# A change to a kernel

A Trainium2 kernel in raw Bass. Each change is traced through the code before it is run; then its result is given, and at the end why.

## The inputs

From the reference program:

~~~python
kernel_name = 'mk_adaln_d1_jaxref_r8_0d29f3'
_drawn_inputs = setup_inputs
def setup_inputs(seed: int=0):
    np.random.seed(seed)
    _w = jnp.asarray
    def _L0_attn_setup():
        import jax, jax.numpy as jnp
        import numpy as np
        EPS = 1.1920929e-07
        def _rms(x):
            return x * jax.lax.rsqrt(jnp.mean(x * x, axis=-1, keepdims=True) + EPS)
        key = jax.random.key(seed)
        k0, k1, k2, k3 = jax.random.split(key, 4)
        B, S, D, DFF = (4, 256, 256, 1024)
        x = jax.random.normal(k0, (B, S, D), dtype=jnp.float32)
        w_qkv = jax.random.normal(k1, (3 * D, D), dtype=jnp.float32) * 0.02
        w_swiglu = jax.random.normal(k2, (2 * DFF, D), dtype=jnp.float32) * 0.02
        w_out = jax.random.normal(k3, (D, DFF), dtype=jnp.float32) * 0.02
        return {'x': x, 'w_qkv': w_qkv, 'w_swiglu': w_swiglu, 'w_out': w_out}
    _L0_attn_in = _L0_attn_setup()
    def _L0_ffn_setup():
        import jax, jax.numpy as jnp
        import numpy as np
        DIM_IN = 256
        DIM_HIDDEN = 1024
        key = jax.random.key(seed)
        k_x, k_g, k_u, k_d = jax.random.split(key, 4)
        s_in = 1.0 / np.sqrt(DIM_IN)
        s_hid = 1.0 / np.sqrt(DIM_HIDDEN)
        x = jax.random.normal(k_x, (4, 256, DIM_IN), dtype=jnp.float32)
        w_gate = jax.random.uniform(k_g, (DIM_HIDDEN, DIM_IN), jnp.float32, -s_in, s_in)
        w_up = jax.random.uniform(k_u, (DIM_HIDDEN, DIM_IN), jnp.float32, -s_in, s_in)
        w_down = jax.random.uniform(k_d, (DIM_IN, DIM_HIDDEN), jnp.float32, -s_hid, s_hid)
        return {'x': x, 'w_gate': w_gate, 'w_up': w_up, 'w_down': w_down}
    _L0_ffn_in = _L0_ffn_setup()
    _L0_c = _w((lambda *s: np.random.randn(*s).astype(np.float32) * 0.05)(1, 256))
    _L0_wmod = _w((lambda *s: np.random.randn(*s).astype(np.float32) * 0.05)(256, 6 * 256) * 256 ** (-0.5))
    _d = {'L0_attn_x': _L0_attn_in['x'], 'L0_attn_w_qkv': _L0_attn_in['w_qkv'], 'L0_attn_w_swiglu': _L0_attn_in['w_swiglu'], 'L0_attn_w_out': _L0_attn_in['w_out'], 'L0_ffn_w_gate': _L0_ffn_in['w_gate'], 'L0_ffn_w_up': _L0_ffn_in['w_up'], 'L0_ffn_w_down': _L0_ffn_in['w_down'], 'L0_c': _L0_c, 'L0_wmod': _L0_wmod}
    _x0 = _d['L0_attn_x']
    _d['L0_attn_x'] = jax.random.normal(jax.random.fold_in(jax.random.key(seed), 1), (1, 2048, 256), dtype=_x0.dtype)
    del _x0
    return _d
def setup_inputs(seed=0):
    import zlib
    import numpy as np
    out = dict(_drawn_inputs(seed))
    spreads = {}
    factors = {'L0_attn_w_qkv': 8.0,
     'L0_attn_w_swiglu': 8.0,
     'L0_attn_w_out': 8.0,
     'L0_ffn_w_gate': 8.0,
     'L0_ffn_w_up': 8.0,
     'L0_ffn_w_down': 8.0}
    for name, (base, spread) in spreads.items():
        noise = np.random.default_rng([zlib.crc32(name.encode()), seed]).standard_normal(out[name].shape)
        drawn = base * np.exp(spread * noise) if base else spread * noise
        out[name] = jnp.asarray(drawn.astype(out[name].dtype))
    for name, factor in factors.items():
        out[name] = (out[name] * factor).astype(out[name].dtype)
    return out
~~~

## The kernel

This version passes the check below. Parts that the changes do not touch are left out, as marked.

~~~python
import concourse.bass as bass
from concourse import mybir
from contextlib import ExitStack
P = 128
S, D, F = 2048, 256, 1024
CH = 512
NC = S // CH
TT = CH // P
KD = D // P
J = F // P
LN_EPS = 1e-05
RMS_EPS = 1.1920929e-07
CUM_EPS = 1e-06
GATE_MIN = 0.25
MIX, FFN = 0, 1
BLOCKS = [(MIX, 0)]
for _c in range(NC - 1):
    BLOCKS += [(MIX, _c + 1), (FFN, _c)]
BLOCKS.append((FFN, NC - 1))
NB = len(BLOCKS)
LAG = 2
HS_SLOTS = LAG + 1
PROJECT_IN = {1: 2, 3: 3}
SCAN_IN = {0: 1, 2: 2, 4: 3}
SCAN_AT = {0: 2, 2: 1, 4: 1}
TRANSIT = [(w, 0) for w in "hqkvs"] + [(w, 1) for w in "hqkvs"]
for _b in range(1, NB + 1):
    _mix = BLOCKS[_b - 1][0] == MIX
    if _b in PROJECT_IN:
        TRANSIT += [("back", _b - 1)] + [(w, PROJECT_IN[_b]) for w in "hqk"]
        TRANSIT += [("x", BLOCKS[_b - 1][1])] * _mix + [("v", PROJECT_IN[_b])]
    else:
        TRANSIT += [("s", SCAN_IN.get(_b))] * (_b in SCAN_IN) + [("back", _b - 1)]
        TRANSIT += [("x", BLOCKS[_b - 1][1])] * _mix
def turn(what, which):
    return TRANSIT.index((what, which))
def adaln_kernel(nc, x_d, c_d, wmod_d, wqkv_d, wmix_up_d, wmix_out_d, wffn_up_d, wffn_down_d, out_d):
    f32, f32r = mybir.dt.float32, mybir.dt.float32r
    ACT, ALU = mybir.ActivationFunctionType, mybir.AluOpType
    ctx = ExitStack()
    with ctx:
# ... lines 42 to 53 left out
        def split_pair(name, shape):
            hi = place(name + "_hi", shape, f32r)
            lo = place(name + "_lo", shape, f32r)
            return hi, lo, place(name + "_raw", shape, f32, offset=names[name + "_lo"])
# ... lines 58 to 66 left out
        out_fm = place("out_fm", [P, KD, CH], f32)
# ... lines 68 to 71 left out
        q_fm, k_fm, v_fm = (place(n, [P, KD, CH], f32) for n in ("q_fm", "k_fm", "v_fm"))
        sq_q = place("sq_q", [P, KD, CH], f32, offset=names["hs_tok"])
# ... lines 74 to 81 left out
        mod_scale, mod_shift, gate_tok = (place(n, [P, D], f32) for n in ("mod_scale", "mod_shift", "gate_tok"))
# ... lines 83 to 102 left out
        def pb(name):
            return ctx.enter_context(nc.psum_tensor(name, [P, CH], f32))
        gate_ps = [pb(f"gate_ps{n}") for n in range(2)]
# ... lines 106 to 108 left out
        r_q = sq_q[:, 0, :]
        def k_squares(c):
            return sq_k0 if c == 0 else sq_k
        def sem(name):
            return ctx.enter_context(nc.semaphore(name))
# ... lines 114 to 119 left out
        mod_ps_ok, mod_ok, cols_ok = sem("mod_ps_ok"), sem("mod_ok"), sem("cols_ok")
# ... lines 121 to 125 left out
        resid_ok = sem("resid_ok")
        tr_full = [sem(f"tr_full{n}") for n in range(2)]
        tr_free = [sem(f"tr_free{n}") for n in range(2)]
        h_hi_ok, h_lo_ok = sem("h_hi_ok"), sem("h_lo_ok")
        sq_ok, ss_ok, qkv_ok = sem("sq_ok"), sem("ss_ok"), sem("qkv_ok")
        rk_ok, rq_ok, kn_ok, qn_ok, w_ok, e_ok = (sem(n) for n in ("rk_ok", "rq_ok", "kn_ok", "qn_ok", "w_ok", "e_ok"))
        recip_ok, y_ok, y_hi_ok, y_lo_ok = (sem(n) for n in ("recip_ok", "y_ok", "y_hi_ok", "y_lo_ok"))
        gate_full, up_full, silu_ok, hid_ok, hid_hi_ok, hid_lo_ok, down_done = (
            sem(n) for n in ("gate_full", "up_full", "silu_ok", "hid_ok", "hid_hi_ok", "hid_lo_ok", "down_done"))
        out_taken, x2_ok, stats2_ok, rstd2_ok = sem("out_taken"), sem("x2_ok"), sem("stats2_ok"), sem("rstd2_ok")
        x2_fm_ok, x2_hi_ok, x2_lo_ok = sem("x2_fm_ok"), sem("x2_hi_ok"), sem("x2_lo_ok")
        final_ok, stored = sem("final_ok"), sem("stored")
        def sums_of_squares(engine, wait_ge, link, c):
            for n, (what, sq) in enumerate((("q", sq_q), ("k", k_squares(c)))):
                for f in range(KD):
                    wait_ge(tr_free[f], turn(what, c) + 1)
                if c >= 1:
                    wait_ge(tr_full[n], turn("s", c - 1) + 1)
                link(engine.tensor_tensor(sq[:, 0, :], sq[:, 0, :], sq[:, 1, :], ALU.add))
                link(engine.tensor_scalar(ss_hi[:, n, :], sq[:, 0, :], 1.0, 0.0, ALU.mult, ALU.add))
                engine.tensor_tensor(ss_lo[:, n, :], sq[:, 0, :], ss_hi[:, n, :].bitcast(f32), ALU.subtract).then_inc(ss_ok, 1)
        def y_of(engine, wait_ge, c):
            for f in range(KD):
                wait_ge(recip_ok, KD * c + f + 1)
                engine.tensor_tensor(v_fm[:, f, :], v_fm[:, f, :], q_fm[:, f, :], ALU.mult).then_inc(y_ok, 1)
            for f in range(KD):
                wait_ge(y_hi_ok, KD * c + f + 1)
                engine.tensor_tensor(y_lo[:, f, :], v_fm[:, f, :], y_hi[:, f, :].bitcast(f32), ALU.subtract).then_inc(y_lo_ok, 1)
        block = ctx.enter_context(nc.Block())
        @block.sync
        def _(sp):
# ... lines 157 to 163 left out
            for n in range(2):
                sp.dma_start(up_raw[MIX][:, n * half:(n + 1) * half], wmix_up_d[:, n * half:(n + 1) * half]).then_inc(up_in[MIX], 16)
            sp.dma_start(down_raw[MIX][:, :, :], wmix_out_d).then_inc(down_in[MIX], 16)
            sp.dma_start(tok[:, 1], tok_v[:, 1]).then_inc(tok_in[1], 16)
            for n in range(2):
# ... lines 169 to 173 left out
            for c in range(NC):
                for f in range(2):
                    sp.wait_ge(tr_free[f], turn("back", BLOCKS.index((FFN, c))) + 1)
                    sp.dma_start(out_v[:, c, 2 * f:2 * f + 2], tok[:, c, 2 * f:2 * f + 2]).then_inc(stored, 16)
            sp.wait_ge(stored, 16 * 2 * NC)
        @block.tensor
        def _(pe):
            def modulation():
                pe.wait_ge(wide_ok, KD)
                pe.wait_ge(wmod_in[0], 16)
                for k in range(KD):
                    last = nc.tensor.matmul(gate_ps[0][:, :], silu_c_wide[:, k, :], wmod[:, k, 0:2 * D], start=k == 0, stop=k == KD - 1)
                last.then_inc(mod_ps_ok, 1)
            def modulation_rest():
                pe.wait_ge(wmod_in[1], 16)
                for k in range(KD):
                    last = nc.tensor.matmul(gate_ps[1][:, 0:D], silu_c_wide[:, k, :], wmod[:, k, 2 * D:3 * D], start=k == 0, stop=k == KD - 1)
                last.then_inc(mod_ps_ok, 1)
                for m in range(2, 6):
                    for f in range(KD):
                        for k in range(KD):
                            col = m * D + f * P
                            last = nc.tensor.matmul(up_ps[0][:, m * KD + f:m * KD + f + 1], wmod[:, k, col:col + P],
                                                    silu_c[:, k:k + 1], start=k == 0, stop=k == KD - 1)
                last.then_inc(mod_ps_ok, 1)
            def transit_transpose(what, which, src):
                n = turn(what, which)
                for f in range(KD):
                    if n >= 1:
                        pe.wait_ge(tr_free[f], n)
                    for t in range(TT):
                        last = nc.tensor.transpose(tr_ps[f][:, t * P:(t + 1) * P], src[:, t, f * P:(f + 1) * P], ident[:, :])
                    last.then_inc(tr_full[f], 1)
            def transit_h(c):
                pe.wait_ge(hs_ok, c + 1)
                transit_transpose("h", c, hs_tok)
            def transit_x(c):
                pe.wait_ge(x2_ok, c + 1)
                transit_transpose("x", c, x2_tok)
            def transit_back(b):
                n = turn("back", b)
                pe.wait_ge(out_taken, KD * (b + 1))
                for g in range(2):
                    pe.wait_ge(tr_free[g], n)
                    for u in range(2):
                        for f in range(KD):
                            col = (u * KD + f) * P
                            tt = 2 * g + u
                            last = nc.tensor.transpose(tr_ps[g][:, col:col + P], out_fm[:, f, tt * P:(tt + 1) * P], ident[:, :])
                    last.then_inc(tr_full[g], 1)
            def project(what, c):
                part = "qkv".index(what)
                n = turn(what, c)
                if what == "q":
                    for f in range(KD):
                        pe.wait_ge(tr_free[f], turn("h", c) + 1)
                if c == 0:
                    pe.wait_ge(wqkv_lo_ok, part + 1)
                for f in range(KD):
                    pe.wait_ge(tr_free[f], n)
                    cols_f = slice(f * P, (f + 1) * P)
                    for k in range(KD):
                        nc.tensor.matmul(tr_ps[f][:, :], wqkv_hi[:, part, k, cols_f], h_hi[:, k, :], start=k == 0, stop=False)
                        nc.tensor.matmul(tr_ps[f][:, :], wqkv_hi[:, part, k, cols_f], h_lo[:, k, :], start=False, stop=False)
                        last = nc.tensor.matmul(tr_ps[f][:, :], wqkv_lo[:, part, k, cols_f], h_hi[:, k, :], start=False, stop=k == KD - 1)
                    last.then_inc(tr_full[f], 1)
            def sums(c):
                n = turn("s", c)
                for f in range(2):
                    pe.wait_ge(ss_ok, 2 * c + f + 1)
                    pe.wait_ge(tr_free[f], n)
                    nc.tensor.matmul(tr_ps[f][:, :], ones_r[:, :], ss_hi[:, f, :], start=True, stop=False)
                    nc.tensor.matmul(tr_ps[f][:, :], ones_r[:, :], ss_lo[:, f, :], start=False, stop=True).then_inc(tr_full[f], 1)
# ... lines 247 to 263 left out
            def down_tile(t):
                b, j = divmod(t, J)
                layer, c = BLOCKS[b]
                pe.wait_ge(hid_lo_ok, t + 1)
                if c == 0:
                    pe.wait_ge(w_lo_ok[layer], 2 * j + 2)
                if j == 0 and b >= 1:
                    pe.wait_ge(out_taken, KD * b)
                hi, lo = down_hi[layer], down_lo[layer]
                s = t % HS_SLOTS
                for f in range(KD):
                    cols_f = slice(f * P, (f + 1) * P)
                    nc.tensor.matmul(out_ps[f][:, :], hi[:, j, cols_f], hid_hi[:, s, :], start=j == 0, stop=False)
                    nc.tensor.matmul(out_ps[f][:, :], hi[:, j, cols_f], hid_lo[:, s, :], start=False, stop=False)
                    last = nc.tensor.matmul(out_ps[f][:, :], lo[:, j, cols_f], hid_hi[:, s, :], start=False, stop=j == J - 1)
                last.then_inc(down_done, 1)
            modulation()
            modulation_rest()
            pe.wait_ge(ident_ok, 1)
            transit_h(0)
            pe.wait_ge(ones_ok, 1)
            for what in "qkv":
                project(what, 0)
            sums(0)
            transit_h(1)
            pe.wait_ge(cols_ok, 1)
            for t in range(NB * J):
                b, j = divmod(t, J)
                hidden_tile(t)
                if t >= LAG:
                    down_tile(t - LAG)
                if b == 0:
                    if j < 3:
                        project("qkv"[j], 1)
                    if j == 2:
                        sums(1)
                elif b in PROJECT_IN:
                    c = PROJECT_IN[b]
                    if j == 2:
                        transit_back(b - 1)
                    if j == 3:
                        transit_h(c)
                    if j in (4, 5):
                        project("qk"[j - 4], c)
                    if j == 6 and BLOCKS[b - 1][0] == MIX:
                        transit_x(BLOCKS[b - 1][1])
                    if j == 7:
# ... lines 311 to 327 left out
        def _(act):
            def take_h(c):
                n = turn("h", c)
                for f in range(KD):
                    act.wait_ge(tr_full[f], n + 1)
                    nc.scalar.activation(h_hi[:, f, :], tr_ps[f][:, :], ACT.Copy).then_inc(h_hi_ok, 1)
            def take_squares(what, c):
                dst, sq = (q_fm, sq_q) if what == "q" else (k_fm, k_squares(c))
                n = turn(what, c)
                if c >= 1 and what == "q":
                    act.wait_ge(y_ok, KD * c)
                if c >= 1 and what == "k":
                    act.wait_ge(recip_ok, KD * c)
                    act.wait_ge(resid_ok, c + 1)
                for f in range(KD):
                    act.wait_ge(tr_full[f], n + 1)
                    nc.scalar.activation(dst[:, f, :], tr_ps[f][:, :], ACT.Copy).then_inc(qkv_ok, 1)
                    nc.scalar.activation(sq[:, f, :], tr_ps[f][:, :], ACT.Square).then_inc(tr_free[f], 1)
            def take_v(c):
                n = turn("v", c)
                if c >= 1:
                    act.wait_ge(y_lo_ok, KD * c)
                for f in range(KD):
                    act.wait_ge(tr_full[f], n + 1)
                    nc.scalar.activation(v_fm[:, f, :], tr_ps[f][:, :], ACT.Copy).then_inc(tr_free[f], 1)
            def rms_factors(c):
                n = turn("s", c)
                r_k = k_squares(c)[:, 0, :]
                for f, r in ((1, r_k), (0, r_q)):
                    act.wait_ge(tr_full[f], n + 1)
                    nc.scalar.activation(r, tr_ps[f][:, :], ACT.Ln, scale=1.0 / D, bias=eps_col[:, :]).then_inc(tr_free[f], 1)
                act.wait_ge(tr_free[1], n + 1)
                nc.scalar.activation(r_k, r_k, ACT.Exp, scale=-0.5).then_inc(rk_ok, 1)
                act.wait_ge(tr_free[0], n + 1)
                nc.scalar.activation(r_q, r_q, ACT.Exp, scale=-0.5).then_inc(rq_ok, 1)
            def exp_k(c):
                for f in range(KD):
                    act.wait_ge(kn_ok, KD * c + f + 1)
                    nc.scalar.activation(k_fm[:, f, :], k_fm[:, f, :], ACT.Exp).then_inc(w_ok, 1)
            def exp_q(c):
                for f in range(KD):
                    act.wait_ge(qn_ok, KD * c + f + 1)
                    nc.scalar.activation(q_fm[:, f, :], q_fm[:, f, :], ACT.Exp, scale=-1.0).then_inc(e_ok, 1)
            def y_high(c):
                if c >= 1:
                    act.wait_ge(up_full, J * (BLOCKS.index((MIX, c - 1)) + 1))
                for f in range(KD):
                    act.wait_ge(y_ok, KD * c + f + 1)
                    nc.scalar.activation(y_hi[:, f, :], v_fm[:, f, :], ACT.Copy).then_inc(y_hi_ok, 1)
            def h_squares(c):
                act.wait_ge(h_ok, c + 1)
                if c >= 1:
                    act.wait_ge(qn_ok, KD * c)
                for t in range(TT):
                    last = nc.scalar.activation(hs_tok[:, t, :], h_tok[:, t, :], ACT.Square, accum_out=h_sum[:, t:t + 1])
                last.then_inc(h_sum_ok, 1)
            def take_out(b):
                layer, c = BLOCKS[b]
                if b >= 1:
                    act.wait_ge(tr_full[1], turn("back", b - 1) + 1)
                    if BLOCKS[b - 1][0] == MIX:
                        act.wait_ge(x2_lo_ok, KD * (BLOCKS[b - 1][1] + 1))
# ... lines 390 to 393 left out
            def take_x(c):
                n = turn("x", c)
                for f in range(KD):
                    act.wait_ge(tr_full[f], n + 1)
                    nc.scalar.activation(x2_fm[:, f, :], tr_ps[f][:, :], ACT.Identity, scale=cols[:, 4, f:f + 1],
                                         bias=cols[:, 3, f:f + 1]).then_inc(tr_free[f], 1)
                if c >= 1:
                    act.wait_ge(up_full, J * (BLOCKS.index((FFN, c - 1)) + 1))
                for f in range(KD):
                    act.wait_ge(tr_free[f], n + 1)
                    nc.scalar.activation(x2_hi[:, f, :], x2_fm[:, f, :], ACT.Copy).then_inc(x2_hi_ok, 1)
            def split_hi(layer, j):
                nc.scalar.activation(up_hi[layer][:, j], up_raw[layer][:, j], ACT.Copy).then_inc(w_hi_ok[layer], 1)
                nc.scalar.activation(down_hi[layer][:, j], down_raw[layer][:, j], ACT.Copy).then_inc(w_hi_ok[layer], 1)
            def silu_tile(t):
                act.wait_ge(gate_full, t + 1)
                if t >= 2:
                    act.wait_ge(hid_lo_ok, t - 1)
                nc.scalar.activation(hid[:, t % 2, :], gate_ps[t % 2][:, :], ACT.Silu).then_inc(silu_ok, 1)
            def hi_tile(t):
                act.wait_ge(hid_ok, t + 1)
                if t >= HS_SLOTS:
                    act.wait_ge(down_done, t - HS_SLOTS + 1)
                nc.scalar.activation(hid_hi[:, t % HS_SLOTS, :], hid[:, t % 2, :], ACT.Copy).then_inc(hid_hi_ok, 1)
            act.wait_ge(c_in, 16)
            nc.scalar.activation(silu_c[:, :], c_sb[:, :], ACT.Silu).then_inc(silu_c_ok, 1)
            act.wait_ge(consts, 1)
            h_squares(0)
            act.wait_ge(wqkv_in, 16)
            for part in range(3):
                nc.scalar.activation(wqkv_hi[:, part], wqkv_raw[:, part], ACT.Copy).then_inc(wqkv_hi_ok, 1)
            take_h(0)
            take_squares("q", 0)
            take_squares("k", 0)
            take_v(0)
            rms_factors(0)
            exp_k(0)
            exp_q(0)
            act.wait_ge(up_in[MIX], 32)
            act.wait_ge(down_in[MIX], 16)
            for j in range(J):
                split_hi(MIX, j)
            h_squares(1)
            take_h(1)
            y_high(0)
            act.wait_ge(cols_ok, 1)
            for t in range(NB * J + 1):
                b, j = divmod(t, J)
# ... lines 442 to 444 left out
                    hi_tile(t - 1)
                if b == NB:
                    break
                if b in SCAN_IN:
                    if j == SCAN_AT[b]:
                        rms_factors(SCAN_IN[b])
                    if j == SCAN_AT[b] + 1:
                        exp_k(SCAN_IN[b])
                    if j == SCAN_AT[b] + 2:
                        exp_q(SCAN_IN[b])
                    if j == 7:
                        y_high(SCAN_IN[b])
                if b == 0:
                    if j in (0, 1):
                        take_squares("qk"[j], 1)
                    if j == 1:
                        take_v(1)
                    continue
                if j == 0 and b - 1 in SCAN_IN and b >= 2:
                    take_x(BLOCKS[b - 2][1])
# ... lines 465 to 471 left out
                if b in PROJECT_IN:
# ... lines 473 to 475 left out
                    if j == 3:
                        take_h(c)
                    if j in (4, 5):
                        take_squares("qk"[j - 4], c)
                    if j == 7:
                        take_v(c)
                if b not in SCAN_IN and j == 6 and BLOCKS[b - 1][0] == MIX:
# ... lines 483 to 485 left out
        def _(dve):
            steps = [0]
            def link(ins):
                steps[0] += 1
                ins.then_inc(dve_step, 1)
                dve.wait_ge(dve_step, steps[0])
            def token_stats(src, st, mv, done):
                for t in range(TT):
                    last = nc.vector.bn_stats(st[:, t, :], src[:, t, :])
                link(last)
                for t in range(TT):
                    last = nc.vector.bn_aggr(mv[:, t, :], st[:, t, :])
                last.then_inc(done, 1)
            def normalise(dst, src, mv, rs, rs_ok, n, done):
                dve.wait_ge(rs_ok, n)
                for t in range(TT):
                    last = nc.vector.tensor_scalar(dst[:, t, :], src[:, t, :], mv[:, t, 0:1], rs[:, t:t + 1], ALU.subtract, ALU.mult)
                last.then_inc(done, 1)
            def ln1(c):
                dve.wait_ge(tok_in[c], 16)
                if c >= 1:
                    dve.wait_ge(kn_ok, KD * c)
                token_stats(tok[:, c], stats, mean_var, stats_ok)
                normalise(h_tok, tok[:, c], mean_var, rstd, rstd_ok, c + 1, norm_ok)
            def take_h(c):
                for f in range(KD):
                    dve.wait_ge(h_hi_ok, KD * c + f + 1)
                    nc.vector.tensor_tensor(h_lo[:, f, :], tr_ps[f][:, :], h_hi[:, f, :].bitcast(f32), ALU.subtract).then_inc(tr_free[f], 1)
            def k_norm(c):
                dve.wait_ge(rk_ok, c + 1)
                r_k = k_squares(c)[:, 0, :]
                for f in range(KD):
                    nc.vector.tensor_tensor(k_fm[:, f, :], k_fm[:, f, :], r_k, ALU.mult).then_inc(kn_ok, 1)
            def scan(c, f):
                dve.wait_ge(w_ok, KD * c + f + 1)
                link(nc.vector.tensor_tensor(v_fm[:, f, :], v_fm[:, f, :], k_fm[:, f, :], ALU.mult))
                link(nc.vector.tensor_tensor_scan(k_fm[:, f, :], one_col[:, :].to_broadcast([P, CH]), k_fm[:, f, :],
                                                  carry[:, 0, f:f + 1], ALU.mult, ALU.add))
                link(nc.vector.tensor_tensor_scan(v_fm[:, f, :], one_col[:, :].to_broadcast([P, CH]), v_fm[:, f, :],
                                                  carry[:, 1, f:f + 1], ALU.mult, ALU.add))
                nc.vector.tensor_copy(carry[:, 0, f:f + 1], k_fm[:, f, CH - 1:CH])
                link(nc.vector.tensor_copy(carry[:, 1, f:f + 1], v_fm[:, f, CH - 1:CH]))
            def denominator(c, f):
                dve.wait_ge(e_ok, KD * c + f + 1)
                link(nc.vector.scalar_tensor_tensor(out=q_fm[:, f, :], in0=q_fm[:, f, :], scalar=1.0, in1=k_fm[:, f, :],
                                                    op0=ALU.add, op1=ALU.mult))
                nc.vector.reciprocal(q_fm[:, f, :], q_fm[:, f, :]).then_inc(recip_ok, 1)
            def take_back(b):
                layer, c = BLOCKS[b]
                n = turn("back", b)
                if layer == MIX:
                    dve.wait_ge(resid_ok, c + 1)
                for g in range(2):
                    dve.wait_ge(tr_full[g], n + 1)
                    rows = tok[:, c, 2 * g:2 * g + 2, :].rearrange("p t d -> p (t d)")
                    nc.vector.tensor_tensor(rows, tr_ps[g][:, :], rows, ALU.add).then_inc(tr_free[g], 1)
                if layer == FFN:
                    return
                for g in range(2):
                    dve.wait_ge(tr_free[g], n + 1)
                token_stats(tok[:, c], stats2, mean_var2, stats2_ok)
                if c >= 1:
                    for f in range(KD):
                        dve.wait_ge(tr_full[f], turn("x", c - 1) + 1)
                normalise(x2_tok, tok[:, c], mean_var2, rstd2, rstd2_ok, c + 1, x2_ok)
            def take_x(c):
                for f in range(KD):
                    dve.wait_ge(x2_hi_ok, KD * c + f + 1)
                    nc.vector.tensor_tensor(x2_lo[:, f, :], x2_fm[:, f, :], x2_hi[:, f, :].bitcast(f32), ALU.subtract).then_inc(x2_lo_ok, 1)
# ... lines 555 to 577 left out
            normalise(h_tok, tok[:, 0], mean_var, rstd, rstd_ok, 1, norm_ok)
            dve.wait_ge(norm_ok, 1)
            wide = mod_scale[:, :].unsqueeze(1).to_broadcast([P, TT, D])
            link(nc.vector.tensor_tensor(h_tok[:, :, :], h_tok[:, :, :], wide, ALU.mult))
            wide = mod_shift[:, :].unsqueeze(1).to_broadcast([P, TT, D])
            nc.vector.tensor_tensor(h_tok[:, :, :], h_tok[:, :, :], wide, ALU.add).then_inc(h_ok, 1)
            dve.wait_ge(h_rms_ok, 1)
            for t in range(TT):
                last = nc.vector.tensor_scalar(hs_tok[:, t, :], h_tok[:, t, :], h_rms[:, t:t + 1], None, ALU.mult)
            last.then_inc(hs_ok, 1)
            for part in range(3):
                dve.wait_ge(wqkv_hi_ok, part + 1)
                nc.vector.tensor_tensor(wqkv_lo[:, part], wqkv_raw[:, part], wqkv_hi[:, part].bitcast(f32), ALU.subtract).then_inc(wqkv_lo_ok, 1)
            def gate_of(dst, src, tmp):
                link(nc.vector.tensor_scalar(tmp, src, 0.0, 2.0, ALU.is_ge, ALU.mult))
                link(nc.vector.tensor_scalar(dst, src, GATE_MIN, None, ALU.max))
                link(nc.vector.scalar_tensor_tensor(out=dst, in0=src, scalar=-1.0, in1=dst, op0=ALU.mult, op1=ALU.max))
                return nc.vector.scalar_tensor_tensor(out=dst, in0=tmp, scalar=-1.0, in1=dst, op0=ALU.add, op1=ALU.mult)
            dve.wait_ge(mod_ps_ok, 2)
            gate_of(gate_tok[:, :], gate_ps[1][:, 0:D], q_fm[:, 0, 0:D]).then_inc(mod_ok, 1)
            dve.wait_ge(mod_ps_ok, 3)
            col_ps = up_ps[0][:, 0:6 * KD].rearrange("p (m f) -> p m f", f=KD)
            link(gate_of(cols[:, 2, :], col_ps[:, 2, :], col_t[:, 0, :]))
            link(gate_of(cols[:, 5, :], col_ps[:, 5, :], col_t[:, 1, :]))
            nc.vector.tensor_copy(cols[:, 3, :], col_ps[:, 3, :])
            nc.vector.tensor_scalar(cols[:, 4, :], col_ps[:, 4, :], 1.0, None, ALU.add).then_inc(cols_ok, 1)
            take_h(0)
            sums_of_squares(nc.vector, dve.wait_ge, link, 0)
            k_norm(0)
            for f in range(KD):
                scan(0, f)
            for f in range(KD):
                denominator(0, f)
            ln1(1)
            y_of(nc.vector, dve.wait_ge, 0)
            take_h(1)
            for t in range(NB * J + 1):
                b, j = divmod(t, J)
                if t < NB * J:
# ... lines 617 to 620 left out
                    break
                if b in SCAN_IN:
                    c = SCAN_IN[b]
                    if b == 0 and j == 1:
                        sums_of_squares(nc.vector, dve.wait_ge, link, c)
                    if j == SCAN_AT[b]:
                        k_norm(c)
                    for f in range(KD):
                        if j == SCAN_AT[b] + 1 + f:
                            scan(c, f)
                        if j == SCAN_AT[b] + 3 + f:
                            denominator(c, f)
                if b == 0:
                    continue
                if j == 0 and b - 1 in SCAN_IN and b >= 2:
                    take_x(BLOCKS[b - 2][1])
# ... lines 637 to 647 left out
        def _(pool):
            steps = [0]
            def link(ins):
                steps[0] += 1
                ins.then_inc(pool_step, 1)
                pool.wait_ge(pool_step, steps[0])
            def power_of(dst, src, by, plus, done):
                link(nc.gpsimd.tensor_scalar(dst, src, by, plus, ALU.mult, ALU.add))
                nc.gpsimd.tensor_tensor(dst, dst, minus_half[:, :], ALU.pow).then_inc(done, 1)
            def token_rstd(c):
                pool.wait_ge(stats_ok, c + 1)
                power_of(rstd[:, :], mean_var[:, :, 1], 1.0, LN_EPS, rstd_ok)
            def token_rstd2(c):
                pool.wait_ge(stats2_ok, c + 1)
                power_of(rstd2[:, :], mean_var2[:, :, 1], 1.0, LN_EPS, rstd2_ok)
            def token_rms(c):
                pool.wait_ge(h_sum_ok, c + 1)
                power_of(h_rms[:, :], h_sum[:, :], 1.0 / D, RMS_EPS, h_rms_ok)
            def modulate(c):
                pool.wait_ge(norm_ok, c + 1)
                wide = mod_scale[:, :].unsqueeze(1).to_broadcast([P, TT, D])
                link(nc.gpsimd.tensor_tensor(h_tok[:, :, :], h_tok[:, :, :], wide, ALU.mult))
                wide = mod_shift[:, :].unsqueeze(1).to_broadcast([P, TT, D])
                nc.gpsimd.tensor_tensor(h_tok[:, :, :], h_tok[:, :, :], wide, ALU.add).then_inc(h_ok, 1)
            def scale_by_rms(c):
                pool.wait_ge(h_rms_ok, c + 1)
                for t in range(TT):
                    last = nc.gpsimd.tensor_scalar(hs_tok[:, t, :], h_tok[:, t, :], h_rms[:, t:t + 1], 0.0, ALU.mult, ALU.add)
                last.then_inc(hs_ok, 1)
            def residual(c):
                pool.wait_ge(mod_ok, 1)
                pool.wait_ge(hs_ok, c + 1)
                wide = gate_tok[:, :].unsqueeze(1).to_broadcast([P, TT, D])
                link(nc.gpsimd.tensor_tensor(h_tok[:, :, :], h_tok[:, :, :], wide, ALU.mult))
                nc.gpsimd.tensor_tensor(tok[:, c], tok[:, c], h_tok[:, :, :], ALU.add).then_inc(resid_ok, 1)
            def q_norm(c):
                pool.wait_ge(rq_ok, c + 1)
                for f in range(KD):
                    nc.gpsimd.tensor_tensor(q_fm[:, f, :], q_fm[:, f, :], r_q, ALU.mult).then_inc(qn_ok, 1)
            def split_lo(layer, j):
                pool.wait_ge(w_hi_ok[layer], 2 * j + 2)
                for hi, lo, raw in ((up_hi, up_lo, up_raw), (down_hi, down_lo, down_raw)):
                    nc.gpsimd.tensor_tensor(lo[layer][:, j], raw[layer][:, j], hi[layer][:, j].bitcast(f32), ALU.subtract).then_inc(w_lo_ok[layer], 1)
            link(nc.gpsimd.memset(ident[:, :], 0.0))
            nc.gpsimd.affine_select(out=ident[:, :], in_=ident[:, :], compare_op=ALU.not_equal, fill=1.0, base=0,
                                    pattern=[[-1, P]], channel_multiplier=1).then_inc(ident_ok, 1)
            pool.wait_ge(consts, 1)
            token_rstd(0)
            token_rms(0)
            residual(0)
            q_norm(0)
            for j in range(J):
                split_lo(MIX, j)
            token_rstd(1)
            modulate(1)
            token_rms(1)
            scale_by_rms(1)
            residual(1)
            for b in range(NB):
                if b in PROJECT_IN:
                    c = PROJECT_IN[b]
# ... lines 709 to 715 left out
                    if b == 1:
                        for j in range(4):
                            split_lo(FFN, j)
                    sums_of_squares(nc.gpsimd, pool.wait_ge, link, c)
                    if b == 1:
                        for j in range(4, J):
                            split_lo(FFN, j)
                elif b in SCAN_IN:
                    q_norm(SCAN_IN[b])
                    y_of(nc.gpsimd, pool.wait_ge, SCAN_IN[b])
                if b not in PROJECT_IN and b >= 1 and BLOCKS[b - 1][0] == MIX:
                    token_rstd2(BLOCKS[b - 1][1])
def kernel(L0_attn_x, L0_attn_w_qkv, L0_attn_w_swiglu, L0_attn_w_out, L0_ffn_w_gate, L0_ffn_w_up, L0_ffn_w_down, L0_c, L0_wmod):
    import numpy as np
    import concourse.bacc as bacc
    from concourse.bass_utils import run_bass_kernel_spmd
    def lay(a, shape, order):
        return np.ascontiguousarray(np.asarray(a).reshape(shape).transpose(order))
    arrays = {
        "x": np.ascontiguousarray(L0_attn_x),
        "c": lay(L0_c, (KD, P), (1, 0)),
        "wmod": lay(L0_wmod, (KD, P, 6 * D), (1, 0, 2)),
        "wqkv": lay(L0_attn_w_qkv, (3, D, KD, P), (3, 0, 2, 1)),
        "wmix_up": lay(L0_attn_w_swiglu, (2, J, P, KD, P), (4, 1, 3, 0, 2)),
        "wmix_out": lay(L0_attn_w_out, (D, J, P), (2, 1, 0)),
        "wffn_up": lay(np.stack([np.asarray(L0_ffn_w_up), np.asarray(L0_ffn_w_gate)]), (2, J, P, KD, P), (4, 1, 3, 0, 2)),
        "wffn_down": lay(L0_ffn_w_down, (D, J, P), (2, 1, 0)),
    }
    nc = bacc.Bacc("TRN2", target_bir_lowering=False, num_devices=1)
    f32 = mybir.dt.float32
    ins = [nc.dram_tensor(n, a.shape, f32, kind="ExternalInput").ap() for n, a in arrays.items()]
    out = nc.dram_tensor("out", (1, S, D), f32, kind="ExternalOutput").ap()
    adaln_kernel(nc, *ins, out)
    return run_bass_kernel_spmd(nc, [arrays], core_ids=[0]).results[0]["out"]
~~~

## The check

Each version is built for the chip and then run in the instruction-level simulator with its race detector on. The run must end, and the outputs must be finite and agree with the reference within bounds. A version can fail by a data race, a semaphore race, a deadlock, NaN or inf, wrong values, a read of memory that it has not written, or a refusal by the build. The simulator fills memory that was never written with NaN and refuses most reads of bytes that still belong to an earlier tile. The race detector takes semaphore waits and drains, with what follows from them, as order. Queue order serves between TensorE's matmuls and transposes, except in the row-tile case below; on another engine it does not order a compute instruction's write after an earlier compute instruction's read, whatever the distance. It also counts as data races, when nothing orders them, two engines on one PSUM bank and 32-partition quadrant, reads included; two matmuls from different row tiles of one tiling mode into one bank and quadrant; and two Pool instructions in which different Q7 cores both read or both write the same 16 partitions, the cores being counted from each operand's start partition. A wait on an engine's compute instruction covers its earlier compute instructions. Most reads of SBUF or PSUM bytes last written under another tensor's name are refused, padding included.

## Change 1, to the kernel above

~~~diff
--- before.py
+++ after.py
@@ -18,20 +18,22 @@
     BLOCKS += [(MIX, _c + 1), (FFN, _c)]
 BLOCKS.append((FFN, NC - 1))
 NB = len(BLOCKS)
+LN_EXP, SILU = "natural_log_exp_and_others", "silu_and_others"
 LAG = 2
 HS_SLOTS = LAG + 1
 PROJECT_IN = {1: 2, 3: 3}
 SCAN_IN = {0: 1, 2: 2, 4: 3}
-SCAN_AT = {0: 2, 2: 1, 4: 1}
-TRANSIT = [(w, 0) for w in "hqkvs"] + [(w, 1) for w in "hqkvs"]
+SCAN_AT = {0: 3, 2: 1, 4: 1}
+TRANSIT = [(w, 0) for w in "hkqvs"] + [(w, 1) for w in "hkqvs"]
 for _b in range(1, NB + 1):
     _mix = BLOCKS[_b - 1][0] == MIX
     if _b in PROJECT_IN:
-        TRANSIT += [("back", _b - 1)] + [(w, PROJECT_IN[_b]) for w in "hqk"]
+        TRANSIT += [("back", _b - 1)] + [(w, PROJECT_IN[_b]) for w in "hkq"]
         TRANSIT += [("x", BLOCKS[_b - 1][1])] * _mix + [("v", PROJECT_IN[_b])]
     else:
         TRANSIT += [("s", SCAN_IN.get(_b))] * (_b in SCAN_IN) + [("back", _b - 1)]
         TRANSIT += [("x", BLOCKS[_b - 1][1])] * _mix
+PARTS = "kqv"
 def turn(what, which):
     return TRANSIT.index((what, which))
 def adaln_kernel(nc, x_d, c_d, wmod_d, wqkv_d, wmix_up_d, wmix_out_d, wffn_up_d, wffn_down_d, out_d):
@@ -129,14 +131,15 @@
         h_hi_ok, h_lo_ok = sem("h_hi_ok"), sem("h_lo_ok")
         sq_ok, ss_ok, qkv_ok = sem("sq_ok"), sem("ss_ok"), sem("qkv_ok")
         rk_ok, rq_ok, kn_ok, qn_ok, w_ok, e_ok = (sem(n) for n in ("rk_ok", "rq_ok", "kn_ok", "qn_ok", "w_ok", "e_ok"))
-        recip_ok, y_ok, y_hi_ok, y_lo_ok = (sem(n) for n in ("recip_ok", "y_ok", "y_hi_ok", "y_lo_ok"))
+        den_ok, ln_ok, guess_ok = sem("den_ok"), sem("ln_ok"), sem("guess_ok")
+        y_ok, y_hi_ok, y_lo_ok = (sem(n) for n in ("y_ok", "y_hi_ok", "y_lo_ok"))
         gate_full, up_full, silu_ok, hid_ok, hid_hi_ok, hid_lo_ok, down_done = (
             sem(n) for n in ("gate_full", "up_full", "silu_ok", "hid_ok", "hid_hi_ok", "hid_lo_ok", "down_done"))
         out_taken, x2_ok, stats2_ok, rstd2_ok = sem("out_taken"), sem("x2_ok"), sem("stats2_ok"), sem("rstd2_ok")
         x2_fm_ok, x2_hi_ok, x2_lo_ok = sem("x2_fm_ok"), sem("x2_hi_ok"), sem("x2_lo_ok")
         final_ok, stored = sem("final_ok"), sem("stored")
         def sums_of_squares(engine, wait_ge, link, c):
-            for n, (what, sq) in enumerate((("q", sq_q), ("k", k_squares(c)))):
+            for n, (what, sq) in enumerate((("k", k_squares(c)), ("q", sq_q))):
                 for f in range(KD):
                     wait_ge(tr_free[f], turn(what, c) + 1)
                 if c >= 1:
@@ -144,10 +147,9 @@
                 link(engine.tensor_tensor(sq[:, 0, :], sq[:, 0, :], sq[:, 1, :], ALU.add))
                 link(engine.tensor_scalar(ss_hi[:, n, :], sq[:, 0, :], 1.0, 0.0, ALU.mult, ALU.add))
                 engine.tensor_tensor(ss_lo[:, n, :], sq[:, 0, :], ss_hi[:, n, :].bitcast(f32), ALU.subtract).then_inc(ss_ok, 1)
-        def y_of(engine, wait_ge, c):
-            for f in range(KD):
-                wait_ge(recip_ok, KD * c + f + 1)
-                engine.tensor_tensor(v_fm[:, f, :], v_fm[:, f, :], q_fm[:, f, :], ALU.mult).then_inc(y_ok, 1)
+        def y_low(engine, wait_ge, c):
+            if c >= 1:
+                wait_ge(up_full, J * (BLOCKS.index((MIX, c - 1)) + 1))
             for f in range(KD):
                 wait_ge(y_hi_ok, KD * c + f + 1)
                 engine.tensor_tensor(y_lo[:, f, :], v_fm[:, f, :], y_hi[:, f, :].bitcast(f32), ALU.subtract).then_inc(y_lo_ok, 1)
@@ -222,9 +224,9 @@
                             last = nc.tensor.transpose(tr_ps[g][:, col:col + P], out_fm[:, f, tt * P:(tt + 1) * P], ident[:, :])
                     last.then_inc(tr_full[g], 1)
             def project(what, c):
-                part = "qkv".index(what)
+                part = PARTS.index(what)
                 n = turn(what, c)
-                if what == "q":
+                if what == "k":
                     for f in range(KD):
                         pe.wait_ge(tr_free[f], turn("h", c) + 1)
                 if c == 0:
@@ -278,14 +280,13 @@
                     last = nc.tensor.matmul(out_ps[f][:, :], lo[:, j, cols_f], hid_hi[:, s, :], start=False, stop=j == J - 1)
                 last.then_inc(down_done, 1)
             modulation()
-            modulation_rest()
             pe.wait_ge(ident_ok, 1)
             transit_h(0)
+            for what in "kqv":
+                project(what, 0)
             pe.wait_ge(ones_ok, 1)
-            for what in "qkv":
-                project(what, 0)
             sums(0)
-            transit_h(1)
+            modulation_rest()
             pe.wait_ge(cols_ok, 1)
             for t in range(NB * J):
                 b, j = divmod(t, J)
@@ -293,9 +294,11 @@
                 if t >= LAG:
                     down_tile(t - LAG)
                 if b == 0:
-                    if j < 3:
-                        project("qkv"[j], 1)
-                    if j == 2:
+                    if j == 0:
+                        transit_h(1)
+                    if 1 <= j < 4:
+                        project("kqv"[j - 1], 1)
+                    if j == 3:
                         sums(1)
                 elif b in PROJECT_IN:
                     c = PROJECT_IN[b]
@@ -304,7 +307,7 @@
                     if j == 3:
                         transit_h(c)
                     if j in (4, 5):
-                        project("qk"[j - 4], c)
+                        project("kq"[j - 4], c)
                     if j == 6 and BLOCKS[b - 1][0] == MIX:
                         transit_x(BLOCKS[b - 1][1])
                     if j == 7:
@@ -337,7 +340,7 @@
                 if c >= 1 and what == "q":
                     act.wait_ge(y_ok, KD * c)
                 if c >= 1 and what == "k":
-                    act.wait_ge(recip_ok, KD * c)
+                    act.wait_ge(y_ok, KD * c)
                     act.wait_ge(resid_ok, c + 1)
                 for f in range(KD):
                     act.wait_ge(tr_full[f], n + 1)
@@ -353,13 +356,11 @@
             def rms_factors(c):
                 n = turn("s", c)
                 r_k = k_squares(c)[:, 0, :]
-                for f, r in ((1, r_k), (0, r_q)):
+                for f, r, done in ((0, r_k, rk_ok), (1, r_q, rq_ok)):
                     act.wait_ge(tr_full[f], n + 1)
                     nc.scalar.activation(r, tr_ps[f][:, :], ACT.Ln, scale=1.0 / D, bias=eps_col[:, :]).then_inc(tr_free[f], 1)
-                act.wait_ge(tr_free[1], n + 1)
-                nc.scalar.activation(r_k, r_k, ACT.Exp, scale=-0.5).then_inc(rk_ok, 1)
-                act.wait_ge(tr_free[0], n + 1)
-                nc.scalar.activation(r_q, r_q, ACT.Exp, scale=-0.5).then_inc(rq_ok, 1)
+                    act.wait_ge(tr_free[f], n + 1)
+                    nc.scalar.activation(r, r, ACT.Exp, scale=-0.5).then_inc(done, 1)
             def exp_k(c):
                 for f in range(KD):
                     act.wait_ge(kn_ok, KD * c + f + 1)
@@ -368,6 +369,12 @@
                 for f in range(KD):
                     act.wait_ge(qn_ok, KD * c + f + 1)
                     nc.scalar.activation(q_fm[:, f, :], q_fm[:, f, :], ACT.Exp, scale=-1.0).then_inc(e_ok, 1)
+            def recip_guess(c):
+                for f in range(KD):
+                    act.wait_ge(den_ok, KD * c + f + 1)
+                    nc.scalar.activation(k_fm[:, f, :], q_fm[:, f, :], ACT.Ln).then_inc(ln_ok, 1)
+                    act.wait_ge(ln_ok, KD * c + f + 1)
+                    nc.scalar.activation(k_fm[:, f, :], k_fm[:, f, :], ACT.Exp, scale=-1.0).then_inc(guess_ok, 1)
             def y_high(c):
                 if c >= 1:
                     act.wait_ge(up_full, J * (BLOCKS.index((MIX, c - 1)) + 1))
@@ -417,25 +424,29 @@
                 nc.scalar.activation(hid_hi[:, t % HS_SLOTS, :], hid[:, t % 2, :], ACT.Copy).then_inc(hid_hi_ok, 1)
             act.wait_ge(c_in, 16)
             nc.scalar.activation(silu_c[:, :], c_sb[:, :], ACT.Silu).then_inc(silu_c_ok, 1)
+            nc.scalar.preload_act_table_set(LN_EXP)
             act.wait_ge(consts, 1)
             h_squares(0)
             act.wait_ge(wqkv_in, 16)
             for part in range(3):
                 nc.scalar.activation(wqkv_hi[:, part], wqkv_raw[:, part], ACT.Copy).then_inc(wqkv_hi_ok, 1)
             take_h(0)
+            take_squares("k", 0)
             take_squares("q", 0)
-            take_squares("k", 0)
             take_v(0)
             rms_factors(0)
             exp_k(0)
             exp_q(0)
             act.wait_ge(up_in[MIX], 32)
             act.wait_ge(down_in[MIX], 16)
-            for j in range(J):
+            for j in range(J // 2):
+                split_hi(MIX, j)
+            recip_guess(0)
+            nc.scalar.preload_act_table_set(SILU)
+            y_high(0)
+            for j in range(J // 2, J):
                 split_hi(MIX, j)
             h_squares(1)
-            take_h(1)
-            y_high(0)
             act.wait_ge(cols_ok, 1)
             for t in range(NB * J + 1):
                 b, j = divmod(t, J)
@@ -447,17 +458,25 @@
                     break
                 if b in SCAN_IN:
                     if j == SCAN_AT[b]:
+                        nc.scalar.preload_act_table_set(LN_EXP)
                         rms_factors(SCAN_IN[b])
                     if j == SCAN_AT[b] + 1:
+                        nc.scalar.preload_act_table_set(LN_EXP)
                         exp_k(SCAN_IN[b])
-                    if j == SCAN_AT[b] + 2:
                         exp_q(SCAN_IN[b])
-                    if j == 7:
+                    if j == SCAN_AT[b] + 3:
+                        nc.scalar.preload_act_table_set(LN_EXP)
+                        recip_guess(SCAN_IN[b])
+                    if j in (SCAN_AT[b], SCAN_AT[b] + 1, SCAN_AT[b] + 3):
+                        nc.scalar.preload_act_table_set(SILU)
+                    if j == (7 if b == 0 else 6):
                         y_high(SCAN_IN[b])
                 if b == 0:
-                    if j in (0, 1):
-                        take_squares("qk"[j], 1)
-                    if j == 1:
+                    if j == 0:
+                        take_h(1)
+                    if j in (1, 2):
+                        take_squares("kq"[j - 1], 1)
+                    if j == 3:
                         take_v(1)
                     continue
                 if j == 0 and b - 1 in SCAN_IN and b >= 2:
@@ -476,7 +495,7 @@
                     if j == 3:
                         take_h(c)
                     if j in (4, 5):
-                        take_squares("qk"[j - 4], c)
+                        take_squares("kq"[j - 4], c)
                     if j == 7:
                         take_v(c)
                 if b not in SCAN_IN and j == 6 and BLOCKS[b - 1][0] == MIX:
@@ -527,9 +546,15 @@
                 link(nc.vector.tensor_copy(carry[:, 1, f:f + 1], v_fm[:, f, CH - 1:CH]))
             def denominator(c, f):
                 dve.wait_ge(e_ok, KD * c + f + 1)
-                link(nc.vector.scalar_tensor_tensor(out=q_fm[:, f, :], in0=q_fm[:, f, :], scalar=1.0, in1=k_fm[:, f, :],
+                nc.vector.scalar_tensor_tensor(out=q_fm[:, f, :], in0=q_fm[:, f, :], scalar=1.0, in1=k_fm[:, f, :],
+                                               op0=ALU.add, op1=ALU.mult).then_inc(den_ok, 1)
+            def reciprocal(c, f):
+                dve.wait_ge(guess_ok, KD * c + f + 1)
+                link(nc.vector.tensor_tensor(q_fm[:, f, :], q_fm[:, f, :], k_fm[:, f, :], ALU.mult))
+                link(nc.vector.scalar_tensor_tensor(out=q_fm[:, f, :], in0=q_fm[:, f, :], scalar=-2.0, in1=k_fm[:, f, :],
                                                     op0=ALU.add, op1=ALU.mult))
-                nc.vector.reciprocal(q_fm[:, f, :], q_fm[:, f, :]).then_inc(recip_ok, 1)
+                nc.vector.scalar_tensor_tensor(out=v_fm[:, f, :], in0=v_fm[:, f, :], scalar=-1.0, in1=q_fm[:, f, :],
+                                               op0=ALU.mult, op1=ALU.mult).then_inc(y_ok, 1)
             def take_back(b):
                 layer, c = BLOCKS[b]
                 n = turn("back", b)
@@ -588,6 +613,10 @@
             for part in range(3):
                 dve.wait_ge(wqkv_hi_ok, part + 1)
                 nc.vector.tensor_tensor(wqkv_lo[:, part], wqkv_raw[:, part], wqkv_hi[:, part].bitcast(f32), ALU.subtract).then_inc(wqkv_lo_ok, 1)
+            take_h(0)
+            sums_of_squares(nc.vector, dve.wait_ge, link, 0)
+            k_norm(0)
+            ln1(1)
             def gate_of(dst, src, tmp):
                 link(nc.vector.tensor_scalar(tmp, src, 0.0, 2.0, ALU.is_ge, ALU.mult))
                 link(nc.vector.tensor_scalar(dst, src, GATE_MIN, None, ALU.max))
@@ -601,16 +630,12 @@
             link(gate_of(cols[:, 5, :], col_ps[:, 5, :], col_t[:, 1, :]))
             nc.vector.tensor_copy(cols[:, 3, :], col_ps[:, 3, :])
             nc.vector.tensor_scalar(cols[:, 4, :], col_ps[:, 4, :], 1.0, None, ALU.add).then_inc(cols_ok, 1)
-            take_h(0)
-            sums_of_squares(nc.vector, dve.wait_ge, link, 0)
-            k_norm(0)
             for f in range(KD):
                 scan(0, f)
+                denominator(0, f)
             for f in range(KD):
-                denominator(0, f)
-            ln1(1)
-            y_of(nc.vector, dve.wait_ge, 0)
-            take_h(1)
+                reciprocal(0, f)
+            y_low(nc.vector, dve.wait_ge, 0)
             for t in range(NB * J + 1):
                 b, j = divmod(t, J)
                 if t < NB * J:
@@ -621,15 +646,18 @@
                     break
                 if b in SCAN_IN:
                     c = SCAN_IN[b]
-                    if b == 0 and j == 1:
+                    if b == 0 and j == 0:
+                        take_h(c)
+                    if b == 0 and j == 2:
                         sums_of_squares(nc.vector, dve.wait_ge, link, c)
                     if j == SCAN_AT[b]:
                         k_norm(c)
                     for f in range(KD):
                         if j == SCAN_AT[b] + 1 + f:
                             scan(c, f)
-                        if j == SCAN_AT[b] + 3 + f:
                             denominator(c, f)
+                        if j == SCAN_AT[b] + 3:
+                            reciprocal(c, f)
                 if b == 0:
                     continue
                 if j == 0 and b - 1 in SCAN_IN and b >= 2:
@@ -694,14 +722,17 @@
             pool.wait_ge(consts, 1)
             token_rstd(0)
             token_rms(0)
-            residual(0)
             q_norm(0)
-            for j in range(J):
+            for j in range(2):
                 split_lo(MIX, j)
             token_rstd(1)
+            for j in range(2, 4):
+                split_lo(MIX, j)
             modulate(1)
             token_rms(1)
             scale_by_rms(1)
+            for j in range(4, J):
+                split_lo(MIX, j)
             residual(1)
             for b in range(NB):
                 if b in PROJECT_IN:
@@ -722,7 +753,7 @@
                             split_lo(FFN, j)
                 elif b in SCAN_IN:
                     q_norm(SCAN_IN[b])
-                    y_of(nc.gpsimd, pool.wait_ge, SCAN_IN[b])
+                    y_low(nc.gpsimd, pool.wait_ge, SCAN_IN[b])
                 if b not in PROJECT_IN and b >= 1 and BLOCKS[b - 1][0] == MIX:
                     token_rstd2(BLOCKS[b - 1][1])
 def kernel(L0_attn_x, L0_attn_w_qkv, L0_attn_w_swiglu, L0_attn_w_out, L0_ffn_w_gate, L0_ffn_w_up, L0_ffn_w_down, L0_c, L0_wmod):
@@ -735,7 +766,7 @@
         "x": np.ascontiguousarray(L0_attn_x),
         "c": lay(L0_c, (KD, P), (1, 0)),
         "wmod": lay(L0_wmod, (KD, P, 6 * D), (1, 0, 2)),
-        "wqkv": lay(L0_attn_w_qkv, (3, D, KD, P), (3, 0, 2, 1)),
+        "wqkv": lay(np.asarray(L0_attn_w_qkv).reshape(3, D, D)[[1, 0, 2]], (3, D, KD, P), (3, 0, 2, 1)),
         "wmix_up": lay(L0_attn_w_swiglu, (2, J, P, KD, P), (4, 1, 3, 0, 2)),
         "wmix_out": lay(L0_attn_w_out, (D, J, P), (2, 1, 0)),
         "wffn_up": lay(np.stack([np.asarray(L0_ffn_w_up), np.asarray(L0_ffn_w_gate)]), (2, J, P, KD, P), (4, 1, 3, 0, 2)),
~~~

### Trace

1. The diff in order.
- Constants: two table-set names, `SCAN_AT[0]` 2→3, `TRANSIT` order h,k,q,v,s, `PARTS="kqv"`.
- Semaphores: `recip_ok` gives way to `den_ok`, `ln_ok`, `guess_ok`. `sums_of_squares` puts k in slot 0 and q in slot 1. `y_of` becomes `y_low`.
- PE: `project` is keyed on "k". `modulation_rest` moves after `sums(0)`. `transit_h(1)` moves to b=0 j=0, projections to j=1..3, `sums(1)` to j=3.
- ACT: `take_squares` k waits `y_ok`. `rms_factors` is reordered and `recip_guess` is new. Table preloads are added, `split_hi` is halved around `recip_guess(0)`, and `take_h(1)` is at t=0.
- DVE: `denominator` and `reciprocal` are split. `take_h(0)`, `sums_of_squares(0)`, `k_norm(0)`, `ln1(1)` move ahead of `gate_of`. `take_h(1)` is at j=0 and the sums at j=2.
- Pool: `residual(0)` is removed, `split_lo(MIX, ...)` is divided 2/2/4, and `y_low` is called.
- Host: `wqkv` parts are permuted [1,0,2].

2. Do the part permutation and turns agree? The host puts K at part 0, Q at 1, V at 2, and `PARTS.index` gives 0,1,2. Turns for chunk 0 are h0=0, k=1, q=2, v=3, s=4; for chunk 1 h=5, k=6, q=7, v=8, s=9. Sums slot 0 is k, and `rms_factors` takes `(0, r_k, rk_ok), (1, r_q, rq_ok)`. `tr_ps[0]` therefore carries k's sum. Consistent.

3. `rms_factors(0)`: `Ln` from `tr_ps[0]` increments `tr_free[0]` to 5, the wait asks for n+1=5, and then the in-place `Exp` runs. The read after write is held by that wait, and the same holds for f=1.

4. New reciprocal arithmetic. With g = exp(-ln d), the guess is in `k_fm`. DVE forms q = d·g, then (q−2)·g, then v·(−1)·that, which is v·g·(2−d·g), one Newton step. The first two are linked. ACT overwrites `k_fm` only after `den_ok`, an increment on the DVE instruction that last read it, which also covers the carry copies. This closes. The operands are SBUF fp32 on DVE and ACT, which both engines may access.

5. The moved `ln1(1)` waits `kn_ok` 2, supplied by `k_norm(0)` just before. Its `normalise` waits `rstd_ok` 2. Pool reaches `token_rstd(1)` after `q_norm(0)` and `split_lo` j=0,1. The second of those waits `w_hi_ok` ≥ 4. ACT supplies 4 after `exp_q(0)`, which needs `qn_ok` from `q_norm(0)`. ACT's first half gives up to 8 without further DVE work, so no cycle arises here.

6. Scratch of the gate: the unchanged line `gate_of(gate_tok[:, :], gate_ps[1][:, 0:D], q_fm[:, 0, 0:D])` writes its `tmp` into `q_fm`. It formerly ran before `take_h(0)`, hence before q was projected. Now it runs after `ln1(1)`. Does it race with `q_norm(0)` or `exp_q(0)`? Step 5's chain orders it: `rstd_ok` 2 comes after Pool's wait on `w_hi_ok` 4, and that count on ACT covers `exp_q(0)`. So there is no race. The contents are nevertheless lost: `q_fm[:, 0, 0:256]` holds e^(−q), and `gate_of` replaces it by 0 or 2. `denominator(0, 0)` then computes (tmp+1)·k from that. This is finite and wrong for 256 tokens, a values fault if the run ends.

7. Which waits go with the removed `residual(0)`? It did `tok[:, 0] += h_tok*gate` and `.then_inc(resid_ok, 1)`. No hunk adds it back; the Pool prologue now reads `token_rms(0)`, `q_norm(0)`, and later only `residual(1)`. The left-out Pool lines sit inside `if b in PROJECT_IN`, with c=2 or 3, and start no earlier than b=1. The left-out lines are unchanged from a version that already had this one call for chunk 0.
The waits on `resid_ok` are `act.wait_ge(resid_ok, c + 1)` in `take_squares("k", c)` for c≥1, and `dve.wait_ge(resid_ok, c + 1)` in `take_back`.

8. The count by hand. Before the block loop Pool executes `residual(1)` only, so `resid_ok` = 1. `residual(1)` itself can finish: `mod_ok` comes from the DVE gate and `hs_ok` 2 from `scale_by_rms(1)`. ACT at t=1 (b=0, j=1) calls `take_squares("k", 1)`: `y_ok` 2 is met by `reciprocal(0, f)`, then it waits for `resid_ok` ≥ 2. The value is 1.
Can anything raise it? Pool's loop at b=0 is in `SCAN_IN`, so it calls `q_norm(1)`, which waits `rq_ok` 2. That comes from ACT's `rms_factors(1)` at j=3, behind the blocked j=1. Pool never reaches b=1. The cycle is ACT (`resid_ok` 2) → Pool (`rq_ok` 2) → ACT.

9. The other engines. DVE at j=2 enters `sums_of_squares(1)` and waits `tr_free[f]` ≥ turn("k",1)+1 = 7, which `take_squares("k", 1)` would give. PE's `project("q", 1)` waits `tr_free` 7 as well. Neither frees ACT.

10. Does a race come first in the prologue?
- `sq_q` shares `hs_tok`. ACT writes it after `tr_full` of the q projection, hence after the h transposes.
- `scale_by_rms(1)` rewrites `hs_tok` after `norm_ok` 2 and `h_rms_ok` 2, which lie behind `q_norm(0)`.
- ACT's `h_squares(1)` waits `h_ok` 2 and `qn_ok` 2.
- DVE writes `h_tok` for chunk 1 after `h_rms_ok` and `rstd_ok` 2, past chunk 0's reads.
- `take_h(1)` overwrites `h_hi` after `tr_full` ≥ 6, past the v projection.
- `modulation_rest` writes `gate_ps[1]` and `up_ps[0]`, read by DVE behind `mod_ps_ok` 2 and 3 and released by `cols_ok`.
No race shows in the printed lines. The place of `sq_k0`, and `hidden_tile`, are left out and not judged.

11. `preload_act_table_set` is a builder call whose rules are not printed. ScalarE does have both exp and ln in `natural_log_exp_and_others`, as the Trainium skill's "ScalarE: Activation LUTs" states.

12. Weighing. The missing `resid_ok` increment stops ACT at t=1 on every schedule, with Pool, DVE and PE stuck behind it. The overwritten `q_fm` would give wrong values, but outputs are compared only after a run that ends. The forecast is a hang, with an unseen alias or a builder objection as the lesser risk.

Verdict before the run: it deadlocks (chance of passing: 2 in 100).

### Result

The version deadlocked.

~~~text
DeadlockException: Deadlock detected!
simulate(): machine quiescent with 31 timeline(s) still parked — deadlock:
  core 0 I-129: parked on SemWait { wait: SyncWait { sync_type: semaphore, id: 139, ant_name: Some("tr_free0"), wait_mode: sem_ge_imm, wait_value: Some(20), wait_reg: None }, receive_overhead_ns: 0 }
  core 0 I-2046: parked on SemWait { wait: SyncWait { sync_type: semaphore, id: 136, ant_name: Some("resid_ok"), wait_mode: sem_ge_imm, wait_value: Some(2), wait_reg: None }, receive_overhead_ns: 4 }
  core 0 I-2854: parked on SemWait { wait: SyncWait { sync_type: semaphore, id: 160, ant_name: Some("silu_ok"), wait_mode: sem_ge_imm, wait_value: Some(3), wait_reg: None }, receive_overhead_ns: 11 }
  core 0 I-315: parked on SemWait { wait: SyncWait { sync_type: semaphore, id: 139, ant_name: Some("tr_free0"), wait_mode: sem_ge_imm, wait_value: Some(7), wait_reg: None }, receive_overhead_ns: 29 }
  core 0 I-3526: parked on SemWait { wait: SyncWait { sync_type: semapho
~~~

## Trying a fix

Step 8 found it: ACT's line, `resid_ok` 2, lacks `residual(0)`; DVE stops at `silu_ok` 3, PE at `tr_free0` 7. Restoration requires `ln1(1)` after the gate. Step 6's scratch also moves. Another slip: at j=3 `rms_factors(1)` precedes `take_v(1)`, which `sums(1)` needs. The message is cut.

~~~diff
--- before.py
+++ after.py
@@ -477,5 +477,5 @@
                     if j in (1, 2):
                         take_squares("kq"[j - 1], 1)
-                    if j == 3:
+                    if j == 2:
                         take_v(1)
                     continue
@@ -617,5 +617,4 @@
             sums_of_squares(nc.vector, dve.wait_ge, link, 0)
             k_norm(0)
-            ln1(1)
             def gate_of(dst, src, tmp):
                 link(nc.vector.tensor_scalar(tmp, src, 0.0, 2.0, ALU.is_ge, ALU.mult))
@@ -624,5 +623,5 @@
                 return nc.vector.scalar_tensor_tensor(out=dst, in0=tmp, scalar=-1.0, in1=dst, op0=ALU.add, op1=ALU.mult)
             dve.wait_ge(mod_ps_ok, 2)
-            gate_of(gate_tok[:, :], gate_ps[1][:, 0:D], q_fm[:, 0, 0:D]).then_inc(mod_ok, 1)
+            gate_of(gate_tok[:, :], gate_ps[1][:, 0:D], sq_q[:, 1, 0:D]).then_inc(mod_ok, 1)
             dve.wait_ge(mod_ps_ok, 3)
             col_ps = up_ps[0][:, 0:6 * KD].rearrange("p (m f) -> p m f", f=KD)
@@ -631,4 +630,5 @@
             nc.vector.tensor_copy(cols[:, 3, :], col_ps[:, 3, :])
             nc.vector.tensor_scalar(cols[:, 4, :], col_ps[:, 4, :], 1.0, None, ALU.add).then_inc(cols_ok, 1)
+            ln1(1)
             for f in range(KD):
                 scan(0, f)
@@ -724,4 +724,5 @@
             token_rms(0)
             q_norm(0)
+            residual(0)
             for j in range(2):
                 split_lo(MIX, j)
~~~

`residual(0)` now gets `mod_ok` before `ln1(1)` needs `rstd_ok` 2, and reads chunk 0's `h_tok` before it is replaced. `sq_q[:, 1]` is free after the linked sum, and `norm_ok` 2 orders its later reuse as `hs_tok`. `take_v(1)` at j=2 frees the turn that `sums(1)` needs before ACT reaches `rms_factors(1)`. A pass is likely; unseen aliases, left-out schedule lines and the accuracy of the new reciprocal remain risks. Chance of passing: 77 in 100.

The patched version passed the check.

The run confirms that the five edits together end the hang and give values within bounds (not run on a chip). It proves no hunk alone: neither the scratch move nor the `take_v(1)` move was tried by itself. The patch cures the fault. It gives up chunk 1's early `ln1(1)`, which now also follows the column gates, though `mod_ok` alone was needed. The try's placing of DVE at `silu_ok` rests on left-out lines.

## Why change 1 failed

The rule is code arithmetic: a wait for a count that the increments still able to come cannot reach never ends. Before the change, `residual(0)` in the Pool prologue gave the first `resid_ok` increment. For the transit banks, where one engine both takes a turn and waits for the next, the take that frees the turn has to be issued before that wait; `take_v(1)` at j=1 stood ahead of `rms_factors(1)` at j=2. A chip would hang too.

The trace in hindsight. The forecast was right, and by the right cause. Steps 7 and 8 decided it.

Step 9 is likely false in "DVE at j=2 enters `sums_of_squares(1)`". The message parks an instruction on `silu_ok` 3, which fits DVE's tile work at t=2, before those sums; the deciding lines are left out and the message names no engine.

The trace missed the second cycle at j=3 between `rms_factors(1)` and `take_v(1)`; the patched version takes v at j=2. It also did not note that restoring `residual(0)` ahead of `token_rstd(1)` alone would close another cycle, since `ln1(1)` stood before the gate that gives `mod_ok`. Step 6's lost `q_fm` contents hold by the code (not run); the patched version puts the scratch in `sq_q[:, 1, 0:D]`. The passing run bears out that step 11's preload call meets no build objection.

To carry over. When a reordering drops a call, count that call's semaphore increments against every remaining wait on those semaphores. When a consumer's loop index moves, check on the same engine that the take which frees its PSUM bank is issued before it.
